# A change to a kernel

A Trainium2 kernel in raw Bass. Each change is traced through the code before it is run; then its result is given, and at the end why.

## The inputs

From the reference program:

~~~python
kernel_name = 'mk_recurrent_d1_jaxref_r8_bcf1b4'
_drawn_inputs = setup_inputs
def setup_inputs(seed: int=0):
    np.random.seed(seed)
    _w = jnp.asarray
    def _L0_attn_setup():
        import jax, jax.numpy as jnp
        import numpy as np
        import math
        B, T, D = (4, 512, 128)
        H, DK, DV, C = (8, 128, 128, 64)
        def _rms_norm(x, eps=1e-06):
            return x * jax.lax.rsqrt(jnp.mean(x * x, axis=-1, keepdims=True) + eps)
        key = jax.random.key(seed)
        ks = jax.random.split(key, 7)
        s = 0.02
        return {'x': jax.random.normal(ks[0], (B, T, D), jnp.float32), 'Wq': jax.random.normal(ks[1], (H * DK, D), jnp.float32) * s, 'Wk': jax.random.normal(ks[2], (H * DK, D), jnp.float32) * s, 'Wv': jax.random.normal(ks[3], (H * DV, D), jnp.float32) * s, 'Wg': jax.random.normal(ks[4], (H, D), jnp.float32) * s, 'bg': jnp.full((H,), 3.0, jnp.float32), 'Wo': jax.random.normal(ks[5], (D, H * DV), jnp.float32) * s, 'qk_gain': jnp.asarray(4.0, jnp.float32)}
    _L0_attn_in = _L0_attn_setup()
    def _L0_ffn_setup():
        import jax, jax.numpy as jnp
        import numpy as np
        DIM = 128
        def _reference_tuple_inner(x, W_r, W_k, W_v, mu_r, mu_k):
            B, T, C = x.shape
            x_prev = jnp.concatenate([jnp.zeros((B, 1, C), x.dtype), x[:, :-1, :]], axis=1)
            xr = mu_r * x + (1.0 - mu_r) * x_prev
            xk = mu_k * x + (1.0 - mu_k) * x_prev
            r = jax.nn.sigmoid(jnp.einsum('btc,dc->btd', xr, W_r))
            k = jnp.einsum('btc,dc->btd', xk, W_k)
            k_act = jnp.square(jax.nn.relu(k))
            out = r * jnp.einsum('btc,dc->btd', k_act, W_v)
            new_state = x[:, -1, :]
            return (out, new_state)
        key = jax.random.key(seed)
        ks = jax.random.split(key, 6)
        B, T, C = (8, 256, DIM)
        x = jax.random.normal(ks[0], (B, T, C), dtype=jnp.float32)
        s = 1.0 / np.sqrt(C)
        W_r = jax.random.uniform(ks[1], (C, C), jnp.float32, -s, s)
        W_k = jax.random.uniform(ks[2], (C, C), jnp.float32, -s, s)
        W_v = jax.random.uniform(ks[3], (C, C), jnp.float32, -s, s)
        mu_r = jax.random.uniform(ks[4], (C,), jnp.float32)
        mu_k = jax.random.uniform(ks[5], (C,), jnp.float32)
        return {'x': x, 'W_r': W_r, 'W_k': W_k, 'W_v': W_v, 'mu_r': mu_r, 'mu_k': mu_k}
    _L0_ffn_in = _L0_ffn_setup()
    _d = {'L0_attn_x': _L0_attn_in['x'], 'L0_attn_Wq': _L0_attn_in['Wq'], 'L0_attn_Wk': _L0_attn_in['Wk'], 'L0_attn_Wv': _L0_attn_in['Wv'], 'L0_attn_Wg': _L0_attn_in['Wg'], 'L0_attn_bg': _L0_attn_in['bg'], 'L0_attn_Wo': _L0_attn_in['Wo'], 'L0_attn_qk_gain': _L0_attn_in['qk_gain'], 'L0_ffn_W_r': _L0_ffn_in['W_r'], 'L0_ffn_W_k': _L0_ffn_in['W_k'], 'L0_ffn_W_v': _L0_ffn_in['W_v'], 'L0_ffn_mu_r': _L0_ffn_in['mu_r'], 'L0_ffn_mu_k': _L0_ffn_in['mu_k']}
    _x0 = _d['L0_attn_x']
    _d['L0_attn_x'] = jax.random.normal(jax.random.fold_in(jax.random.key(seed), 1), (16, 512, 128), dtype=_x0.dtype)
    del _x0
    return _d
def setup_inputs(seed=0):
    import zlib
    import numpy as np
    out = dict(_drawn_inputs(seed))
    spreads = {'L0_attn_bg': (3.0, 0.6)}
    factors = {'L0_attn_Wg': 42.917}
    for name, (base, spread) in spreads.items():
        noise = np.random.default_rng([zlib.crc32(name.encode()), seed]).standard_normal(out[name].shape)
        drawn = base * np.exp(spread * noise) if base else spread * noise
        out[name] = jnp.asarray(drawn.astype(out[name].dtype))
    for name, factor in factors.items():
        out[name] = (out[name] * factor).astype(out[name].dtype)
    return out
~~~

## The kernel

This version passes the check below. Parts that the changes do not touch are left out, as marked.

~~~python
from contextlib import ExitStack
import numpy as np
import concourse.bass as bass
from concourse import mybir
F32 = mybir.dt.float32
F32R = mybir.dt.float32r
BF16 = mybir.dt.bfloat16
ALU = mybir.AluOpType
ACT = mybir.ActivationFunctionType
AX = mybir.AxisListType
P = 128
CH = 64
BANK = 512
# ... lines 14 to 16 left out
def build(nc, x, Wq, Wk, Wv, Wg, bg, Wo, gain, Wr, Wkf, Wvf, mu_r, mu_k, out):
    NSEQ, T, D = x.shape
    H = Wg.shape[0]
    DK = Wq.shape[0] // H
    NT = T // P
    HW = H * D
    HB = BANK // D
    assert D == P and DK == P and T == BANK and H == 2 * HB and NT == 4 and NSEQ % 2 == 0
    SCALE = 1.0 / float(np.sqrt(DK))
    NR = 2 * H
    with ExitStack() as ctx:
# ... lines 28 to 31 left out
        def bank(name, n=1):
            return ctx.enter_context(nc.psum_tensor(name, [P, n * BANK], F32))
        def sem(name):
            return ctx.enter_context(nc.semaphore(name))
        wqk_in = sb("wqk_in", [P, 2 * H, D])
        wq_in, wk_in = wqk_in[:, 0:H, :], wqk_in[:, H:2 * H, :]
        wv_in = sb("wv_in", [P, H, D])
        wo_in = sb("wo_in", [P, HW])
        wg_in = sb("wg_in", [H, D])
        ffn_in = sb("ffn_in", [P, 3, D])
# ... lines 42 to 52 left out
        woT = sb("woT", [P, H, D])
        small_wT = sb("small_wT", [P, 3 * D + H])
        w_hi = sb("w_hi", [P, 3 * HW], F32R)
        w_lo = sb("w_lo", [P, 3 * HW], F32R)
        a_hi = sb("a_hi", [P, HW], F32R)
        a_lo = sb("a_lo", [P, HW], F32R)
        xs = pair("xs", [P, NT, D])
# ... lines 60 to 63 left out
        xn = pair("xn", [P, NT, D])
        xT = pair("xT", [P, 1 + T])
        xT_hi = pair("xT_hi", [P, T], F32R)
# ... lines 67 to 78 left out
        gT = pair("gT", [P, T])
# ... lines 80 to 83 left out
        decay = pair("decay", [P, 2, NT, H])
        q_decay = pair("q_decay", [P, NT, H, 2])
        sgT = sb("sgT", [P, T])
        y = sb("y", [P, NT, D])
# ... lines 88 to 94 left out
        partsT = pair("partsT", [P, P], BF16)
        vp = pair("vp", [P, HW])
# ... lines 97 to 107 left out
        state = sb("state", [P, H, D])
        PJ = [bank("PJ0"), bank("PJ1")]
        SC = bank("SC", 2)
        BK = [bank("BK0"), bank("BK1")]
        OUT = bank("OUT")
        MI = bank("MI")
        SCh = SC[:, :].rearrange("p (h s) -> p h s", h=H)
        MI16 = MI[:, :].bitcast(BF16)
# ... lines 116 to 142 left out
        decay_ready = sem("decay_ready")
# ... lines 144 to 157 left out
        gT_ready = sem("gT_ready")
        proj_filled = sem("proj_filled")
        proj_read = sem("proj_read")
# ... lines 161 to 165 left out
        partsT_filled = sem("partsT_filled")
        partsT_ready = sem("partsT_ready")
# ... lines 168 to 183 left out
        attT_filled = sem("attT_filled")
        attT_ready = sem("attT_ready")
        cross_done = sem("cross_done")
        av_done = sem("av_done")
        incr_filled = sem("incr_filled")
        state_ready = sem("state_ready")
        sg_ready = sem("sg_ready")
        outT_filled = sem("outT_filled")
        y_ready = sem("y_ready")
        block = ctx.enter_context(nc.Block())
        def need(eng, s, n):
# ... lines 195 to 211 stand in the diff
            with eng.Fori(1, NSEQ // 2 - 1) as i:
                run(i * 2, 0, False)
                run(i * 2 + 1, 1, False)
            run(NSEQ - 2, 0, False)
            run(NSEQ - 1, 1, True)
        SPLIT_JOBS = (0, 1, 2, 3, 7, 8, 9, 10)
        def split_dst(n, hi):
            cols = {0: 0, 1: BANK, 2: HW, 3: HW + BANK, 9: 2 * HW, 10: 2 * HW + BANK}
            if n in cols:
                t, c = (w_hi if hi else w_lo), cols[n]
            else:
                t, c = (a_hi if hi else a_lo), (n - 7) * BANK
            return t[:, c:c + BANK]
        @block.sync
        def _(sp):
# ... lines 227 to 232 left out
            for n, w in enumerate((Wr, Wkf, Wvf)):
# ... lines 234 to 239 left out
            def run(s, par, last):
                known = isinstance(s, int)
                if not (known and s + 2 >= NSEQ):
# ... lines 243 to 251 left out
            sp.wait_ge(y_ready, NSEQ)
            sp.dma_start(out[NSEQ - 1].rearrange("(j p) d -> p j d", p=P), y[:, :, :]).then_inc(y_out, 16)
            sp.wait_ge(y_out, 16 * NSEQ)
        NWEIGHTS = 16 * 12
        @block.tensor
        def _(pe):
# ... lines 258 to 260 left out
            for n in range(11):
                need(pe, setup_read, n - 1)
                pb = PJ[n % 2]
                if n < 4:
                    w = (wq_in, wk_in)[n // 2]
                    for i in range(HB):
                        last = pe.transpose(pb[:, i * D:(i + 1) * D], w[:, (n % 2) * HB + i, :], ident[:, :])
                elif n < 6:
                    for i in range(HB):
                        h = (n - 4) * HB + i
                        last = pe.transpose(pb[:, i * D:(i + 1) * D], wo_in[:, h * D:(h + 1) * D], ident[:, :])
                elif n == 6:
                    for i in range(3):
                        pe.transpose(pb[:, i * D:(i + 1) * D], ffn_in[:, i, :], ident[:, :])
                    last = pe.transpose(pb[:, 3 * D:3 * D + H], wg_in[:, :], ident[0:H, 0:H])
                elif n < 9:
                    for i in range(HB):
                        h = (n - 7) * HB + i
                        last = pe.matmul(pb[:, i * D:(i + 1) * D], wq_in[:, h, :], wk_in[:, h, :],
                                         start=True, stop=True)
                else:
                    for i in range(HB):
                        h = (n - 9) * HB + i
                        last = pe.matmul(pb[:, i * D:(i + 1) * D], wv_in[:, h, :], woT[:, h, :],
# ... lines 285 to 291 left out
            def z_stage(s, par):
                pe.wait_ge(xhi_ready, s + 1)
                for j in range(NT):
                    last = pe.matmul(MI[:, j * H:(j + 1) * H], xT[par][:, 1 + j * P:1 + (j + 1) * P],
                                     small_wT[:, 3 * D:3 * D + H], start=True, stop=True)
# ... lines 297 to 303 left out
            def r_stage(s):
                pe.wait_ge(decay_ready, s + 1)
                pe.wait_ge(xrk_ready, s + 1)
                pe.matmul(MI[:, :], small_wT[:, 0:D], xr[:, :], start=True, stop=True).then_inc(r_filled, 1)
            def k_stage(s):
                pe.wait_ge(rexp_ready, s + 1)
                pe.matmul(MI[:, :], small_wT[:, D:2 * D], xk[:, :], start=True, stop=True).then_inc(k_filled, 1)
            def v_stage(s):
                pe.wait_ge(kact_ready, s + 1)
                pe.wait_ge(partsT_ready, s * NT + 2)
                pe.matmul(MI[:, :], small_wT[:, 2 * D:3 * D], k_act[:, :], start=True, stop=True)\
                    .then_inc(v_filled, 1)
            def product(n, pb, hi_lo_pairs):
                need(pe, proj_read, n - 1)
                for i, (lhsT, rhs) in enumerate(hi_lo_pairs):
                    last = pe.matmul(pb[:, :], lhsT, rhs, start=(i == 0), stop=(i == len(hi_lo_pairs) - 1))
                last.then_inc(proj_filled, 1)
            def p_stage(s, par, hs, first_job):
                pe.wait_ge(xlo_ready, s + 1)
                for i, h in enumerate(hs):
                    cols = slice(h * D, (h + 1) * D)
                    product(first_job + i, PJ[h % 2], [(a_hi[:, cols], xT_hi[par][:, :]), (a_hi[:, cols], xT_lo[par][:, :]),
# ... lines 326 to 334 stand in the diff
                    last = pe.matmul(dst[:, i * P:(i + 1) * P], pick[:, j0 + i, :], partsT[b % 2][:, :],
                                     start=True, stop=True)
                return last
            def turn(b, g):
                pe.wait_ge(att_a_ready, g + 1)
                pe.wait_ge(att_b_ready, g + 1)
                for half in range(2):
                    for h in range(half * HB, (half + 1) * HB):
                        last = pe.transpose(SC[:, h * P:(h + 1) * P], att[b][:, h, :], ident[:, :])
# ... lines 344 to 350 stand in the diff
                    if h % HB == 0:
                        pe.wait_ge(attT_ready, g * 2 + 1 + h // HB)
                    last = pe.matmul(OUT[:, j * P:(j + 1) * P], vp[j % 2][:, h * D:(h + 1) * D],
                                     attT[j % 2][:, h, :], start=(j == 0 and h == 0), stop=(h == H - 1))
                last.then_inc(av_done, 1)
            def finish(s):
                pe.wait_ge(sg_ready, s + 1)
                for j in range(NT):
                    last = pe.transpose(OUT[:, j * P:(j + 1) * P], sgT[:, j * P:(j + 1) * P], ident[:, :])
                last.then_inc(outT_filled, 1)
            pe.wait_ge(setup_read, 11)
            xT_stage(0, 0)
            z_stage(0, 0)
            gate_stage(0)
# ... lines 365 to 371 stand in the diff
                    nxt = not (last_s and j == NT - 1)
                    np_, nj = (par, j + 1) if j < NT - 1 else (1 - par, 0)
                    if nxt:
                        if j == NT - 1:
                            pe.wait_ge(xlo_ready, s + 2)
                        project(np_, nj, job(s, j, 0), (0,))
                    pe.wait_ge(parts_ready, g + 1)
                    if j == 0:
                        pe.wait_ge(krelu_ready, s + 1)
                        need(pe, partsT_ready, g)
                    elif j == 2:
                        if last_s:
                            pe.wait_ge(ffn_ready, s + 1)
                        else:
                            pe.wait_ge(xhi_ready, s + 2)
                    elif j == 3 and not last_s:
                        pe.wait_ge(decay_ready, s + 2)
                    else:
# ... lines 390 to 402 stand in the diff
                    elif not (isinstance(s, int) and s == 0):
                        attend(s - 1, 1 - par, NT - 1)
                    for half in range(2):
                        spread(SC[:, half * BANK:(half + 1) * BANK], H + half * HB, j).then_inc(krms_filled, 1)
# ... lines 407 to 420 stand in the diff
                                  mask[:, :, :].rearrange("p h s -> p (h s)"), start=True, stop=False)
                    for half in range(2):
                        pe.wait_ge(pq_ready, g * 2 + half + 1)
                        for h in range(half * HB, (half + 1) * HB):
                            last = pe.matmul(SC[:, h * P:(h + 1) * P], p_q[j % 2][:, h, :],
                                             xT[par][:, 1 + j * P:1 + (j + 1) * P], start=False,
                                             stop=(h % HB == HB - 1))
# ... lines 428 to 433 stand in the diff
                                pe.wait_ge(pdec_ready, s * 6 + 2 * (j - 1) + h // HB + 1)
                            last = pe.matmul(OUT[:, j * P:(j + 1) * P], state[:, h, :], p_dec[:, h, :],
                                             start=(h == 0), stop=False)
                        last.then_inc(cross_done, 1)
                    if j == 3 and not last_s:
                        k_stage(s + 1)
                    if j < NT - 1:
                        for half in range(2):
                            pe.wait_ge(vscaled_ready, s * 6 + 2 * j + half + 1)
                            pe.matmul(BK[half][:, :], xn[par][:, j, :],
# ... lines 444 to 458 stand in the diff
            finish(NSEQ - 1)
        @block.scalar
        def _(act):
            for n in SPLIT_JOBS:
                act.wait_ge(setup_filled, n + 1)
                act.activation(split_dst(n, True), PJ[n % 2][:, :], ACT.Copy).then_inc(setup_hi, 1)
            def norm_stage(s):
                act.wait_ge(var_ready, s + 1)
                act.activation(ln_var[:, :], mean_var[:, :, 1], ACT.Ln, bias=eps[:, 0:1]).then_inc(lnvar_done, 1)
                act.wait_ge(lnvar_done, s + 1)
                act.activation(rstd[:, :], ln_var[:, :], ACT.Exp, scale=-0.5).then_inc(rstd_ready, 1)
            def xT_stage(s, par):
                act.wait_ge(xT_filled, s + 1)
                act.activation(xT[par][:, 1:1 + T], MI[:, :], ACT.Copy).then_inc(xT_ready, 1)
                act.activation(xT_hi[par][:, :], MI[:, :], ACT.Copy).then_inc(xhi_ready, 1)
            def mix_stage(s, par):
                act.wait_ge(xT_ready, s + 1)
                act.wait_ge(small_ready, 2)
                need(act, xrk_ready, s)
                act.activation(mix_r[:, :], xT[par][:, 0:T], ACT.Copy, scale=one_minus_mu[:, 0:1]).then_inc(mix_ready, 1)
                act.activation(mix_k[:, :], xT[par][:, 0:T], ACT.Copy, scale=one_minus_mu[:, 1:2]).then_inc(mix_ready, 1)
# ... lines 480 to 484 left out
            def decay_stage(s, par):
# ... lines 486 to 488 left out
                act.activation(decay[par][:, :, :, :].rearrange("p k j h -> p (k j h)"), MI[:, n:3 * n], ACT.Exp)\
                    .then_inc(decay_ready, 1)
            def r_stage(s):
                act.wait_ge(r_filled, s + 1)
                need(act, rone_done, s)
                act.activation(r_exp[:, :], MI[:, :], ACT.Exp, scale=-1.0).then_inc(rexp_ready, 1)
# ... lines 495 to 503 left out
            def p_stage(s, par, hs, first_job):
                for i, h in enumerate(hs):
                    act.wait_ge(proj_filled, first_job + i + 1)
                    act.activation(p_raw[par][:, h, :], PJ[h % 2][:, :], ACT.Copy).then_inc(proj_read, 1)
            def squares(b, first_job, k):
                act.wait_ge(proj_filled, first_job + k + 1)
                for i in range(HB):
                    last = act.activation(squared[:, k * HB + i, :], PJ[k % 2][:, i * D:(i + 1) * D], ACT.Square,
                                          accum_out=ssq[b][:, k * HB + i:k * HB + i + 1])
                last.then_inc(proj_read, 1)
            def rms_stage(b, first_job, count):
                act.wait_ge(proj_read, first_job + 4)
                act.activation(ln_ms[:, :], ssq[b][:, :], ACT.Ln, bias=eps[:, 1:2], scale=1.0 / DK)\
                    .then_inc(lnms_done, 1)
                act.wait_ge(lnms_done, count)
# ... lines 519 to 527 stand in the diff
            norm_stage(0)
            xT_stage(0, 0)
            mix_stage(0, 0)
            gate_log_stage(0)
            decay_stage(0, 0)
            r_stage(0)
# ... lines 534 to 542 stand in the diff
                    act.activation(attT[b][:, half * HB:(half + 1) * HB, :],
                                   SCh[:, half * HB:(half + 1) * HB, :], ACT.Copy).then_inc(attT_ready, 1)
            def run(s, par, last_s):
                for j in range(NT):
                    g = s * NT + j
                    nxt = not (last_s and j == NT - 1)
                    nb = (j + 1) % 2
                    if nxt:
                        squares(nb, job(s, j, 0), 0)
                    if not (isinstance(s, int) and s == 0 and j == 0):
                        attT_stage(nb, g - 1)
                    if nxt:
                        squares(nb, job(s, j, 0), 1)
                    for half in range(2):
                        act.wait_ge(krms_filled, g * 2 + half + 1)
                        act.activation(k_rms[j % 2][:, half * BANK:(half + 1) * BANK],
                                       SC[:, half * BANK:(half + 1) * BANK], ACT.Copy).then_inc(krms_ready, 1)
                    if nxt:
                        squares(nb, job(s, j, 0), 2)
                    if j == 0 and not last_s:
                        norm_stage(s + 1)
                    if j == 2 and not last_s:
                        mix_stage(s + 1, 1 - par)
                    if j == 3 and not last_s:
                        r_stage(s + 1)
                    if nxt:
# ... lines 569 to 591 stand in the diff
        def _(dve):
            dve.memset(eps[:, 0:1], LN_EPS)
            dve.memset(eps[:, 1:2], RMS_EPS).then_inc(small_ready, 1)
            dve.memset(parts[:, :], 0.0)
            for b in range(2):
                dve.memset(xT[b][:, 0:1], 0.0)
                dve.memset(att[b][:, :, :], 0.0)
                dve.memset(q_decay[b][:, :, :, 0], 1.0)
            dve.memset(span[:, :, :], 0.0).then_inc(zeroed, 1)
            dve.wait_ge(zeroed, 1)
            dve.memset(span[0:CH, 0, :], 1.0)
# ... lines 603 to 605 left out
            dve.tensor_scalar(one_minus_mu[:, :], mu[:, :], -1.0, 1.0, ALU.mult, ALU.add).then_inc(small_ready, 1)
# ... lines 607 to 616 left out
            def norm_stage(s, par):
                dve.wait_ge(var_ready, s + 1)
                dve.wait_ge(rstd_ready, s + 1)
                for j in range(NT):
                    last = dve.tensor_scalar(xn[par][:, j, :], xs[par][:, j, :], mean_var[:, j, 0:1],
                                             rstd[:, j:j + 1], ALU.subtract, ALU.mult)
                last.then_inc(xn_ready, 1)
            def xlo_stage(s, par):
                dve.wait_ge(xhi_ready, s + 1)
                dve.tensor_tensor(xT_lo[par][:, :], xT[par][:, 1:1 + T], xT_hi[par][:, :].bitcast(F32),
                                  ALU.subtract).then_inc(xlo_ready, 1)
            def mix_stage(s, par):
                dve.wait_ge(mix_ready, s * 2 + 2)
                need(dve, k_filled, s)
                dve.scalar_tensor_tensor(xr[:, :], xT[par][:, 1:1 + T], mu[:, 0:1], mix_r[:, :], ALU.mult, ALU.add)
                dve.scalar_tensor_tensor(xk[:, :], xT[par][:, 1:1 + T], mu[:, 1:2], mix_k[:, :], ALU.mult, ALU.add)\
                    .then_inc(xrk_ready, 1)
            def z_stage(s):
                dve.wait_ge(z_filled, s + 1)
                dve.tensor_tensor(zb[:, :, :], MI[:, 0:NT * H].rearrange("p (j h) -> p j h", j=NT),
                                  bg_all[:, :].rearrange("p (o h) -> p o h", o=1).broadcast_to([P, NT, H]), ALU.add)\
                    .then_inc(zb_done, 1)
                dve.wait_ge(zb_done, s + 1)
                dve.scalar_tensor_tensor(z_neg[:, :, :], zb[:, :, :], -1.0, zb[:, :, :], ALU.mult, ALU.min)\
# ... lines 641 to 646 left out
            def r_stage(s, half):
                if half == 0:
                    dve.wait_ge(rexp_ready, s + 1)
                    need(dve, ffn_ready, s)
                    dve.tensor_scalar(r_sig[:, :], r_exp[:, :], 1.0, None, ALU.add).then_inc(rone_done, 1)
                    dve.wait_ge(rone_done, s + 1)
                t = slice(half * HALF, (half + 1) * HALF)
                dve.reciprocal(r_sig[:, t], r_sig[:, t]).then_inc(rsig_done, 1)
            def v_stage(s):
                dve.wait_ge(v_filled, s + 1)
                dve.wait_ge(rsig_done, s * 2 + 2)
                dve.tensor_tensor(ffn[:, :], MI[:, :], r_sig[:, :], ALU.mult).then_inc(ffn_ready, 1)
            def f_stage(s, half):
                if half == 0:
                    dve.wait_ge(fexp_ready, s + 1)
                    dve.tensor_scalar(f_exp[:, :], f_exp[:, :], 1.0, None, ALU.add).then_inc(fone_done, 1)
# ... lines 663 to 665 left out
            def silu_stage(s, par):
                dve.wait_ge(fsig_done, s * 2 + 2)
                dve.tensor_tensor(gT[par][:, :], ffn[:, :], f_exp[:, :], ALU.mult).then_inc(gT_ready, 1)
            def split_factors(step, b, count):
                if step == 0:
                    dve.wait_ge(rms_ready, count)
                    dve.tensor_scalar(rms[b][:, 0:H], rms[b][:, 0:H], gain_all[:, 0:1], None, ALU.mult)\
                        .then_inc(gained, 1)
                elif step == 1:
                    dve.wait_ge(gained, count)
                    need(dve, partsT_filled, count - 1)
                    dve.tensor_copy(parts[:, 0:NR], rms[b][:, :]).then_inc(split_step, 1)
                elif step == 2:
                    dve.wait_ge(split_step, count * 4 - 3)
                    dve.tensor_tensor(res1[:, :], rms[b][:, :], parts[:, 0:NR], ALU.subtract).then_inc(split_step, 1)
                elif step == 3:
                    dve.wait_ge(split_step, count * 4 - 2)
                    dve.tensor_copy(parts[:, NR:2 * NR], res1[:, :]).then_inc(split_step, 1)
                elif step == 4:
                    dve.wait_ge(split_step, count * 4 - 1)
                    dve.tensor_tensor(res2[:, :], res1[:, :], parts[:, NR:2 * NR], ALU.subtract)\
                        .then_inc(split_step, 1)
# ... lines 688 to 693 stand in the diff
                dve.wait_ge(setup_filled, n + 1)
                if n in SPLIT_JOBS:
                    dve.wait_ge(setup_hi, SPLIT_JOBS.index(n) + 1)
                    last = dve.tensor_tensor(split_dst(n, False), PJ[n % 2][:, :], split_dst(n, True).bitcast(F32),
                                             ALU.subtract)
                elif n < 6:
                    last = dve.tensor_copy(woT[:, (n - 4) * HB:(n - 3) * HB, :].rearrange("p h d -> p (h d)"),
                                           PJ[n % 2][:, :])
                else:
                    last = dve.tensor_copy(small_wT[:, :], PJ[n % 2][:, 0:3 * D + H])
                last.then_inc(setup_read, 1)
            norm_stage(0, 0)
            xlo_stage(0, 0)
            z_stage(0)
            gate_stage(0)
            mix_stage(0, 0)
# ... lines 710 to 735 stand in the diff
                        r_stage(s, 1)
                    if j == 1:
                        if not last_s:
                            norm_stage(s + 1, 1 - par)
                        v_stage(s)
                    if j == 2:
                        if not last_s:
                            xlo_stage(s + 1, 1 - par)
# ... lines 744 to 811 stand in the diff
                return v[:, :].rearrange("p (h o) -> p h o", o=1).broadcast_to([P, H, CH])
            sequences(dve, run)
            dve.wait_ge(av_done, NSEQ * NT)
            dve.wait_ge(gT_ready, NSEQ)
            dve.tensor_tensor(sgT[:, :], OUT[:, :], gT[1][:, :], ALU.mult).then_inc(sg_ready, 1)
            dve.wait_ge(outT_filled, NSEQ)
            dve.wait_ge(residual_in, 16 * NSEQ)
            dve.tensor_tensor(y_flat, OUT[:, :], y_flat, ALU.add).then_inc(y_ready, 1)
        @block.gpsimd
        def _(pool):
            pool.memset(ident[:, :], 0.0)
# ... lines 823 to 838 left out
                    .then_inc(pick_ready, 1)
            def run(s, par, last_s):
                for j in range(NT):
                    g = s * NT + j
                    b = j % 2
                    if j == 0:
                        pool.wait_ge(decay_ready, s + 1)
                    need(pool, att_b_ready, g)
                    if j < NT - 1:
                        pool.wait_ge(rms_ready, g + 1)
                        need(pool, incr_filled, s * 6 + 2 * j)
# ... lines 850 to 856 stand in the diff
                            pool.tensor_tensor(
                                v_scaled[:, cs].rearrange("p (h d) -> p h d", h=HB),
                                vp[b][:, cs].rearrange("p (h d) -> p h d", h=HB),
                                v_scale[:, hs].rearrange("p (h o) -> p h o", o=1).broadcast_to([P, HB, D]),
                                ALU.mult).then_inc(vscaled_ready, 1)
                    if j > 0:
                        need(pool, cross_done, s * 3 + j - 1)
                        for half in range(2):
                            pool.wait_ge(pq_ready, g * 2 + half + 1)
                            hs = slice(half * HB, (half + 1) * HB)
                            pool.tensor_tensor(
# ... lines 868 to 870 left out
                                .broadcast_to([P, 2 * HB, CH]), ALU.mult).then_inc(pdec_ready, 1)
# ... lines 872 to 876 left out
                    pool.tensor_tensor(att[b][CH:P, :, CH:P], own[b][CH:P, :, :],
                                       inv_total[b][CH:P, :].rearrange("p (h o) -> p h o", o=1)
                                       .broadcast_to([CH, H, CH]), ALU.mult).then_inc(att_b_ready, 1)
# ... lines 880 to 898 left out
~~~

## The check

Each version is built for the chip and then run in the instruction-level simulator with its race detector on. The run must end, and the outputs must be finite and agree with the reference within bounds. A version can fail by a data race, a semaphore race, a deadlock, NaN or inf, wrong values, a read of memory that it has not written, or a refusal by the build. The simulator fills memory that was never written with NaN and refuses most reads of bytes that still belong to an earlier tile.

## Change 1, to the kernel above

~~~diff
--- before.py
+++ after.py
@@ -195,17 +195,19 @@
             if not (isinstance(n, int) and n <= 0):
                 eng.wait_ge(s, n)
         def job(s, j, k):
-            return 2 * HB + 6 + s * 32 + (0, 6, 12, 22)[j] + k
-        def tile_job(s, j, k):
+            return H + 6 + s * 32 + (0, 6, 12, 22)[j] + k
+        def v_at(j):
+            return 4 if j < 2 else 6
+        def p_at(i):
+            return (4, 5, 8, 9)[i]
+        def v_jobs(s, j):
             if j > 0:
-                return job(s, j - 1, k)
+                return job(s, j - 1, v_at(j - 1)) + 2
             if isinstance(s, int) and s == 0:
-                return 2 * HB + k
-            return job(s - 1, NT - 1, k)
-        def p_job(s, h):
-            if isinstance(s, int) and s == 0:
-                return h
-            return job(s - 1, 2 + h // HB, 6 + h % HB)
+                return H + 6
+            return job(s - 1, NT - 1, v_at(NT - 1)) + 2
+        def p_heads(j, i):
+            return range((j - 2) * HB + i, (j - 2) * HB + i + 2)
         def sequences(eng, run):
             run(0, 0, False)
             run(1, 1, False)
@@ -326,9 +328,9 @@
                                             (a_lo[:, cols], xT_hi[par][:, :])])
             def project(par, j, first_job, ks):
                 t = slice(j * P, (j + 1) * P)
-                for k in ks:
+                for i, k in enumerate(ks):
                     cols = slice(k * BANK, (k + 1) * BANK)
-                    product(first_job + k, PJ[k % 2], [(xT_hi[par][:, t], w_hi[:, cols]), (xT_hi[par][:, t], w_lo[:, cols]),
+                    product(first_job + i, PJ[k % 2], [(xT_hi[par][:, t], w_hi[:, cols]), (xT_hi[par][:, t], w_lo[:, cols]),
                                             (xT_lo[par][:, t], w_hi[:, cols])])
             def spread(dst, j0, b):
                 for i in range(HB):
@@ -344,7 +346,7 @@
                     last.then_inc(attT_filled, 1)
             def attend(s, par, j):
                 g = s * NT + j
-                pe.wait_ge(proj_read, tile_job(s, j, 5) + 1)
+                pe.wait_ge(proj_read, v_jobs(s, j))
                 if j == 0:
                     need(pe, y_ready, s)
                 for h in range(H):
@@ -365,7 +367,7 @@
             r_stage(0)
             k_stage(0)
             p_stage(0, 0, range(H), 0)
-            project(0, 0, 2 * HB, range(6))
+            project(0, 0, H, range(6))
             def run(s, par, last_s):
                 for j in range(NT):
                     g = s * NT + j
@@ -390,13 +392,13 @@
                         pe.wait_ge(partsT_ready, g)
                     pe.transpose(MI16[:, 0:P], parts[:, :], ident16[:, :]).then_inc(partsT_filled, 1)
                     if nxt:
-                        project(np_, nj, job(s, j, 0), (1,))
+                        project(np_, nj, job(s, j, 1), (1,))
                     if not (isinstance(s, int) and s == 0 and j == 0):
                         turn((j + 1) % 2, g - 1)
                     pe.wait_ge(partsT_ready, g + 1)
-                    if j > 0:
-                        pe.wait_ge(state_ready, s * 6 + 2 * j)
                     for half in range(2):
+                        if j > 0:
+                            pe.wait_ge(state_ready, s * 6 + 2 * j - 1 + half)
                         spread(BK[half][:, :], half * HB, j).then_inc(qrms_filled, 1)
                     if j > 0:
                         attend(s, par, j - 1)
@@ -407,14 +409,14 @@
                     if j == 1:
                         v_stage(s)
                     if nxt:
-                        project(np_, nj, job(s, j, 0), (2,))
+                        project(np_, nj, job(s, j, 2), (2,))
                     if j == 2 and not last_s:
                         z_stage(s + 1, 1 - par)
                     if j == 3 and not last_s:
                         pe.wait_ge(partsT_ready, g + 1)
                         r_stage(s + 1)
                     if nxt:
-                        project(np_, nj, job(s, j, 0), (3,))
+                        project(np_, nj, job(s, j, 3), (3,))
                     for half in range(2):
                         pe.wait_ge(krms_ready, g * 2 + half + 1)
                         pe.matmul(SC[:, half * BANK:(half + 1) * BANK], ident16[:, :],
@@ -428,6 +430,8 @@
                         last.then_inc(scores_filled, 1)
                     if j == 0 and not (isinstance(s, int) and s == 0):
                         finish(s - 1)
+                    if j >= 2 and not last_s:
+                        p_stage(s + 1, 1 - par, p_heads(j, 0), job(s, j, p_at(0)))
                     if j > 0:
                         for h in range(H):
                             if h % HB == 0:
@@ -444,15 +448,14 @@
                                       v_scaled[:, half * BANK:(half + 1) * BANK], start=True, stop=True)\
                                 .then_inc(incr_filled, 1)
                     if nxt:
-                        project(np_, nj, job(s, j, 0), (4, 5))
+                        project(np_, nj, job(s, j, v_at(j)), (4, 5))
                     if j == 1 and not last_s:
                         pe.wait_ge(ffn_ready, s + 1)
                         xT_stage(s + 1, 1 - par)
                     if j == 2 and not last_s:
                         gate_stage(s + 1)
-                        p_stage(s + 1, 1 - par, range(HB), job(s, j, 6))
-                    if j == 3 and not last_s:
-                        p_stage(s + 1, 1 - par, range(HB, H), job(s, j, 6))
+                    if j >= 2 and not last_s:
+                        p_stage(s + 1, 1 - par, p_heads(j, 2), job(s, j, p_at(2)))
             sequences(pe, run)
             turn(1, NSEQ * NT - 1)
             attend(NSEQ - 1, 1, NT - 1)
@@ -519,9 +522,9 @@
                 act.activation(rms[b][:, :], ln_ms[:, :], ACT.Exp, scale=-0.5).then_inc(rms_ready, 1)
             def v_stage(b, first_job, tiles_done):
                 need(act, av_done, tiles_done)
-                for k in (4, 5):
-                    act.wait_ge(proj_filled, first_job + k + 1)
-                    act.activation(vp[b][:, (k - 4) * BANK:(k - 3) * BANK], PJ[k % 2][:, :], ACT.Copy)\
+                for i in range(2):
+                    act.wait_ge(proj_filled, first_job + i + 1)
+                    act.activation(vp[b][:, i * BANK:(i + 1) * BANK], PJ[i][:, :], ACT.Copy)\
                         .then_inc(proj_read, 1)
             act.preload_act_table_set("natural_log_exp_and_others")
             act.wait_ge(small_ready, 2)
@@ -534,9 +537,9 @@
             k_stage(0)
             p_stage(0, 0, range(H), 0)
             for k in range(4):
-                squares(0, 2 * HB, k)
-            rms_stage(0, 2 * HB, 1)
-            v_stage(0, 2 * HB, 0)
+                squares(0, H, k)
+            rms_stage(0, H, 1)
+            v_stage(0, H + 4, 0)
             def attT_stage(b, g):
                 for half in range(2):
                     act.wait_ge(attT_filled, g * 2 + half + 1)
@@ -569,23 +572,25 @@
                         squares(nb, job(s, j, 0), 3)
                     if j == 2 and not last_s:
                         gate_log_stage(s + 1)
+                    if nxt:
+                        rms_stage(nb, job(s, j, 0), g + 2)
+                    if j >= 2 and not last_s:
+                        p_stage(s + 1, 1 - par, p_heads(j, 0), job(s, j, p_at(0)))
                     if j == 3 and not last_s:
                         k_stage(s + 1)
-                    if nxt:
-                        rms_stage(nb, job(s, j, 0), g + 2)
-                        v_stage(nb, job(s, j, 0), g)
                     act.wait_ge(shifted_ready, g + 1)
                     act.activation(own[j % 2][:, :, :], own[j % 2][:, :, :], ACT.Exp, scale=SCALE)\
                         .then_inc(exp_ready, 1)
+                    if nxt:
+                        v_stage(nb, job(s, j, v_at(j)), g)
                     if j == 1 and not last_s:
                         xT_stage(s + 1, 1 - par)
                     if j == 1:
                         f_stage(s)
                     if j == 2 and not last_s:
                         decay_stage(s + 1, 1 - par)
-                        p_stage(s + 1, 1 - par, range(HB), job(s, j, 6))
-                    if j == 3 and not last_s:
-                        p_stage(s + 1, 1 - par, range(HB, H), job(s, j, 6))
+                    if j >= 2 and not last_s:
+                        p_stage(s + 1, 1 - par, p_heads(j, 2), job(s, j, p_at(2)))
             sequences(act, run)
             attT_stage(1, NSEQ * NT - 1)
         @block.vector
@@ -688,6 +693,25 @@
                 else:
                     dve.wait_ge(split_step, count * 4)
                     dve.tensor_copy(parts[:, 2 * NR:3 * NR], res2[:, :]).then_inc(parts_ready, 1)
+            def partsT_stage(b, count):
+                dve.wait_ge(partsT_filled, count)
+                dve.tensor_copy(partsT[b][:, :], MI16[:, 0:P]).then_inc(partsT_ready, 1)
+            def state_update(s, par, j, half):
+                if half == 0:
+                    dve.wait_ge(decay_ready, s + 1)
+                    if j > 0:
+                        dve.wait_ge(state_ready, s * 6 + 2 * j)
+                dve.wait_ge(incr_filled, s * 6 + 2 * j + half + 1)
+                if j == 0:
+                    last = dve.tensor_copy(state[:, half * HB:(half + 1) * HB, :].rearrange("p h d -> p (h d)"),
+                                           BK[half][:, :])
+                else:
+                    for i in range(HB):
+                        h = half * HB + i
+                        last = dve.scalar_tensor_tensor(
+                            state[:, h, :], state[:, h, :], decay[par][:, 0, j, h:h + 1],
+                            BK[half][:, i * D:(i + 1) * D], ALU.mult, ALU.add)
+                last.then_inc(state_ready, 1)
             y_flat = y[:, :, :].rearrange("p j d -> p (j d)")
             norm_stats(0, 0, 16)
             for n in range(11):
@@ -710,26 +734,25 @@
             for step in range(6):
                 split_factors(step, 0, 1)
             r_stage(0, 0)
+            partsT_stage(0, 1)
             def run(s, par, last_s):
                 first = isinstance(s, int) and s == 0
                 for j in range(NT):
                     g = s * NT + j
                     b = j % 2
                     nxt = not (last_s and j == NT - 1)
-                    dve.wait_ge(partsT_filled, g + 1)
-                    dve.tensor_copy(partsT[b][:, :], MI16[:, 0:P]).then_inc(partsT_ready, 1)
-                    if j == 0 and not first:
-                        dve.wait_ge(av_done, g)
-                        dve.wait_ge(gT_ready, s)
-                        dve.tensor_tensor(sgT[:, :], OUT[:, :], gT[1 - par][:, :], ALU.mult).then_inc(sg_ready, 1)
                     if j == 0:
-                        dve.wait_ge(proj_read, p_job(s, H - 1) + 1)
+                        dve.wait_ge(proj_read, H if first else job(s - 1, NT - 1, p_at(3)) + 1)
                     for half in range(2):
                         dve.wait_ge(qrms_filled, g * 2 + half + 1)
                         hs = slice(half * HB, (half + 1) * HB)
                         dve.tensor_tensor(p_q[b][:, hs, :], p_raw[par][:, hs, j * P:(j + 1) * P],
                                           BK[half][:, :].rearrange("p (h t) -> p h t", h=HB), ALU.mult)\
                             .then_inc(pq_ready, 1)
+                    if j == 0 and not first:
+                        dve.wait_ge(av_done, g)
+                        dve.wait_ge(gT_ready, s)
+                        dve.tensor_tensor(sgT[:, :], OUT[:, :], gT[1 - par][:, :], ALU.mult).then_inc(sg_ready, 1)
                     if j == 0:
                         if not last_s:
                             norm_stats(s + 1, 1 - par, x_loads(s, par))
@@ -744,68 +767,57 @@
                             z_stage(s + 1)
                         f_stage(s, 0)
                     if j == 3:
+                        if not last_s:
+                            mix_stage(s + 1, 1 - par)
                         f_stage(s, 1)
                     dve.wait_ge(krms_ready, g * 2 + 2)
                     dve.wait_ge(scores_filled, g * 2 + 2)
                     kr = k_rms[b][:, :].rearrange("p (h s) -> p h s", h=H)
+                    if nxt:
+                        split_factors(0, (j + 1) % 2, g + 2)
                     dve.tensor_tensor(own[b][0:CH, :, :], SCh[0:CH, :, 0:CH], kr[0:CH, :, 0:CH], ALU.mult)
+                    if nxt:
+                        split_factors(1, (j + 1) % 2, g + 2)
                     dve.tensor_tensor(own[b][CH:P, :, :], SCh[CH:P, :, CH:P], kr[CH:P, :, CH:P], ALU.mult)\
                         .then_inc(own_ready, 1)
                     if nxt:
-                        split_factors(0, (j + 1) % 2, g + 2)
+                        split_factors(2, (j + 1) % 2, g + 2)
                     dve.wait_ge(own_ready, g + 1)
                     dve.tensor_reduce(top[:, :], own[b][:, :, :], AX.X, ALU.max).then_inc(top_done, 1)
                     if nxt:
-                        split_factors(1, (j + 1) % 2, g + 2)
+                        split_factors(3, (j + 1) % 2, g + 2)
                     dve.wait_ge(top_done, g + 1)
                     dve.tensor_tensor(own[b][:, :, :], own[b][:, :, :], over(top), ALU.subtract)\
                         .then_inc(shifted_ready, 1)
                     if nxt:
-                        split_factors(2, (j + 1) % 2, g + 2)
+                        split_factors(4, (j + 1) % 2, g + 2)
                     dve.tensor_tensor(att[b][CH:P, :, 0:CH], SCh[CH:P, :, 0:CH], kr[CH:P, :, 0:CH], ALU.mult)
                     if j == 2 and not last_s:
                         gate_stage(s + 1)
                     if nxt:
-                        split_factors(3, (j + 1) % 2, g + 2)
+                        split_factors(5, (j + 1) % 2, g + 2)
                     dve.wait_ge(exp_ready, g + 1)
                     dve.tensor_reduce(total[:, :], own[b][:, :, :], AX.X, ALU.add).then_inc(total_done, 1)
-                    if nxt:
-                        split_factors(4, (j + 1) % 2, g + 2)
                     dve.wait_ge(total_done, g + 1)
                     dve.reciprocal(inv_total[b][:, :], total[:, :]).then_inc(inv_ready, 1)
-                    if nxt:
-                        split_factors(5, (j + 1) % 2, g + 2)
                     dve.wait_ge(inv_ready, g + 1)
                     dve.tensor_tensor(att[b][0:CH, :, 0:CH], own[b][0:CH, :, :], over(inv_total[b])[0:CH, :, :],
                                       ALU.mult).then_inc(att_a_ready, 1)
-                    if j == 2 and not last_s:
-                        mix_stage(s + 1, 1 - par)
-                    if j == 3:
-                        silu_stage(s, par)
-                        if not last_s:
-                            r_stage(s + 1, 0)
+                    if j < NT - 1:
+                        state_update(s, par, j, 0)
+                    if nxt:
+                        partsT_stage((j + 1) % 2, g + 2)
+                    if j < NT - 1:
+                        state_update(s, par, j, 1)
                     if j == 0 and not first:
                         dve.wait_ge(outT_filled, s)
                         dve.wait_ge(residual_in, s * 16)
                         dve.tensor_tensor(y_flat, OUT[:, :], y_flat, ALU.add)\
                             .then_inc(y_ready, 1)
-                    if j < NT - 1:
-                        dve.wait_ge(decay_ready, s + 1)
-                        for half in range(2):
-                            dve.wait_ge(incr_filled, s * 6 + 2 * j + half + 1)
-                            if j == 0:
-                                last = dve.tensor_copy(
-                                    state[:, half * HB:(half + 1) * HB, :].rearrange("p h d -> p (h d)"),
-                                    BK[half][:, :])
-                            else:
-                                if half == 0:
-                                    dve.wait_ge(state_ready, s * 6 + 2 * j)
-                                for i in range(HB):
-                                    h = half * HB + i
-                                    last = dve.scalar_tensor_tensor(
-                                        state[:, h, :], state[:, h, :], decay[par][:, 0, j, h:h + 1],
-                                        BK[half][:, i * D:(i + 1) * D], ALU.mult, ALU.add)
-                            last.then_inc(state_ready, 1)
+                    if j == 3:
+                        silu_stage(s, par)
+                        if not last_s:
+                            r_stage(s + 1, 0)
             def x_loads(s, par):
                 return s * 8 + (16 if par == 0 else 24)
             def over(v):
@@ -850,7 +862,7 @@
                         pool.tensor_tensor(v_scale[:, :], rms[b][:, H:NR], decay[par][:, 1, j, :], ALU.mult)\
                             .then_inc(vscale_done, 1)
                         pool.wait_ge(vscale_done, s * 3 + j + 1)
-                        pool.wait_ge(proj_read, tile_job(s, j, 5) + 1)
+                        pool.wait_ge(proj_read, v_jobs(s, j))
                         for half in range(2):
                             hs = slice(half * HB, (half + 1) * HB)
                             cs = slice(half * BANK, (half + 1) * BANK)
~~~

### Trace

1. Hunks in order.
 - Helpers: `job` is rebased on `H` (H == 2*HB == 8, so the same 14). `v_at`, `p_at`, `v_jobs` and `p_heads` are new, and `tile_job` and `p_job` go.
 - PE `project`: numbered by `first_job + i`; still PJ[k % 2].
 - PE `attend`: waits `v_jobs`.
 - PE run: the BK spread waits `state_ready` per half. The p heads split into two pairs at j=2 and j=3, with the V projection (4,5) between them at `v_at(j)`.
 - ACT `v_stage`: takes the V job itself.
 - ACT run: rms and the first p pair come before the exp; V comes after it; the second p pair comes last.
 - DVE: `partsT_stage` and `state_update` become functions. partsT moves to the end of the previous tile, sgT after p_q, mix to j=3, and the split steps, y and silu are reordered.
 - Pool: waits `v_jobs`.

2. Job numbering, middle sequence s=1. The base is 14+32 = 46.
 - j=0 uses 46..49 for k=0..3 and 50,51 for V. j=1 uses 52..57.
 - j=2 starts at 58: k=0..3 are 58..61, p heads 0,1 are `p_at(0)`=4 → 62 and 63, V at `v_at(2)`=6 → 64,65, and heads 2,3 at 8 → 66,67.
 - j=3 starts at 68 and ends at 77. The next base is 78 = 14+64.
 - PE issue order equals job order, and the banks alternate PJ0, PJ1 throughout (k=3 on PJ1, head 0 on PJ0, head 1 on PJ1, V 4 on PJ0). ACT consumes in the same order. No gap for a middle sequence.

3. First trip. `p_stage(0, 0, range(H), 0)` is jobs 0..7 and `project(0, 0, H, range(6))` is 8..13. ACT's `v_stage(0, H + 4, 0)` waits for fills 13 and 14. `v_jobs(0,0)` = 14, all prologue reads. For s=1, `job(0, 3, 6) + 2` = 14+22+8 = 44, which is job 43, V's second, read. That agrees.

4. Last sequence, s=15, `last_s` True. The base is 14+480 = 494. Do the numbers still close when the p jobs vanish?
 - j=0: 494..499. j=1: 500..505. Both are complete, since `v_at` is 4.
 - j=2: `nxt = not (last_s and j == NT - 1)` is True. Jobs 506..509 are issued for k=0..3. `if j >= 2 and not last_s` skips p heads 0,1, so 510 and 511 are never issued.
 - Then `project(np_, nj, job(s, j, v_at(j)), (4, 5))` has first_job = 494+12+6 = 512. `v_at` has no case for the last sequence.
 - `product` begins with `need(pe, proj_read, n - 1)`, so PE waits `proj_read >= 511`.

5. Who can raise `proj_read` to 511? The printed increments are ACT's, in `p_stage`, `squares` and `v_stage`, one per job. After `squares(nb, job(s, j, 0), 3)` reads job 509 the count is 510. ACT's `p_stage` is skipped by the same `not last_s`. The next is `v_stage(nb, job(s, j, v_at(j)), g)`, which waits `proj_filled >= 513` while PE has filled 510. PE waits on ACT for 511 and ACT on PE for 513: neither can move. The removed version used `job(s, j, 0)` with offsets 4,5 for V and put p after it, so its missing jobs lay at the end, where nothing later waited on them.

6. Could an earlier fault come first? PSUM BK: `pe.wait_ge(state_ready, s * 6 + 2 * j - 1 + half)`. For j=1, s=0: half 0 needs 1 and half 1 needs 2. `state_update` increments once per half, after reading BK[half], so BK0 is free at 1. The cross matmul's reads of `state` follow both waits on PE's queue. Ordered.

7. MI and partsT. `partsT_stage((j + 1) % 2, g + 2)` waits `partsT_filled` g+2, which PE produces early in tile j+1. Is there a cycle? PE first needs `parts_ready` g+2, from DVE step 5, issued earlier; and for tile 2 of a middle sequence `xhi_ready`, from ACT's xT_stage in tile 1, which follows PE's wait on `ffn_ready`, a DVE `v_stage` of tile 1 that comes earlier in DVE's tile. For tile 3, `decay_ready` needs DVE's z and gate stages of tile 2, also earlier. For the next tile 0, `krelu_ready` needs k_stage, which waits `rexp_ready` from ACT; no later DVE work enters. Half 1 of `state_update` follows partsT, and PE asks for it only after `partsT_ready`. No cycle. The slot partsT[(j+1)%2] was last read by the k-side spread of tile j-1, which precedes the new transpose on PE; matmuls complete in program order, so the fill orders the overwrite.

8. The moved mix stage: PE's `r_stage(s + 1)` at j=3 waits `xrk_ready`, and DVE's mix now precedes its `krms_ready` wait in that tile. ACT supplies `mix_ready` at j=2. It closes.

9. Split factors start before `own`. Step 0 waits `rms_ready` g+2, and ACT now issues rms before its `shifted_ready` wait, so DVE is served. Consecutive steps wait on `gained` and `split_step`, each one behind. No race on rms, parts, res1 or res2 is apparent here.

10. OUT: sgT reads it after `av_done` g, and `finish(s - 1)` overwrites it after `sg_ready`. y reads it after `outT_filled`, and `attend` with j=0 waits `y_ready` before its writes. It is still ordered after the moves, and the partsT fill for tile 1 precedes that attend on PE, so y being later blocks nothing.

11. vp: ACT overwrites vp[nb] after `av_done` g, which covers tile j-1. Pool's read of that buffer fed `vscaled_ready`, which PE awaited for tile j-1's increment well before V's new fill. Ordered. The omitted Pool and setup lines are not judged.

12. Weighing. The early sequences show consistent job numbers and ordered hand-offs. The last sequence certainly stops on every schedule: at s=15, j=2, PE needs `proj_read` 511 with 510 available, and ACT needs `proj_filled` 513 with 510 available. The build unrolls this final `run`, but nothing printed rejects it, so the halt should appear as a deadlock. A data race on one of the reordered reads is the lesser possibility.

Verdict before the run: it deadlocks (chance of passing: 3 in 100).

### Result

The version deadlocked.

~~~text
DeadlockException: Deadlock detected!
simulate(): machine quiescent with 36 timeline(s) still parked — deadlock:
  core 0 I-137: parked on SemWait { wait: SyncWait { sync_type: semaphore, id: 177, ant_name: Some("y_ready"), wait_mode: sem_ge_imm, wait_value: Some(16), wait_reg: None }, receive_overhead_ns: 0 }
  core 0 I-2941: parked on SemWait { wait: SyncWait { sync_type: semaphore, id: 145, ant_name: Some("proj_read"), wait_mode: sem_ge_imm, wait_value: Some(511), wait_reg: None }, receive_overhead_ns: 29 }
  core 0 I-4480: parked on SemWait { wait: SyncWait { sync_type: semaphore, id: 144, ant_name: Some("proj_filled"), wait_mode: sem_ge_imm, wait_value: Some(513), wait_reg: None }, receive_overhead_ns: 8 }
[cut]
~~~

## Trying a fix

Steps 4 and 5 found it: `proj_read` parked at 511 (I-2941) is PE's wait, `proj_filled` at 513 (I-4480) ACT's; `y_ready` 16 is sync's final wait on `y_ready`. `v_at` must give 4 in the last sequence, also in `v_jobs`, whose 514 for `attend` would otherwise exceed 512.

~~~diff
--- before.py
+++ after.py
@@ -197,14 +197,14 @@
         def job(s, j, k):
             return H + 6 + s * 32 + (0, 6, 12, 22)[j] + k
-        def v_at(j):
-            return 4 if j < 2 else 6
+        def v_at(s, j):
+            return 4 if j < 2 or (isinstance(s, int) and s == NSEQ - 1) else 6
         def p_at(i):
             return (4, 5, 8, 9)[i]
         def v_jobs(s, j):
             if j > 0:
-                return job(s, j - 1, v_at(j - 1)) + 2
+                return job(s, j - 1, v_at(s, j - 1)) + 2
             if isinstance(s, int) and s == 0:
                 return H + 6
-            return job(s - 1, NT - 1, v_at(NT - 1)) + 2
+            return job(s - 1, NT - 1, v_at(s - 1, NT - 1)) + 2
         def p_heads(j, i):
             return range((j - 2) * HB + i, (j - 2) * HB + i + 2)
@@ -449,5 +449,5 @@
                                 .then_inc(incr_filled, 1)
                     if nxt:
-                        project(np_, nj, job(s, j, v_at(j)), (4, 5))
+                        project(np_, nj, job(s, j, v_at(s, j)), (4, 5))
                     if j == 1 and not last_s:
                         pe.wait_ge(ffn_ready, s + 1)
@@ -583,5 +583,5 @@
                         .then_inc(exp_ready, 1)
                     if nxt:
-                        v_stage(nb, job(s, j, v_at(j)), g)
+                        v_stage(nb, job(s, j, v_at(s, j)), g)
                     if j == 1 and not last_s:
                         xT_stage(s + 1, 1 - par)
~~~

In sequence 15, tile 2, V becomes jobs 510 and 511: PE needs `proj_read` 510 and 511, ACT needs `proj_filled` 511 and 512, and the last `attend` needs 512. Looped sequences have a non-int `s` and keep 6, as do 0, 1 and 14. The risk is a race among the reordered stages, or a left-out line that the moved rms or partsT stages upset. The recounted hand-offs close, so a pass is likely. Chance of passing: 86 in 100.

The patched version passed the check.

The pass confirms that the last sequence now ends and that its results agree; the patched version was not run on a chip. It cures the fault and gives up no overlap or moved stage. One slip in the forecast: "PE needs `proj_read` 510 and 511" is false, since `need(pe, proj_read, n - 1)` gives 509 and 510 for jobs 510 and 511.

## Why change 1 failed

The rule comes from the code: a wait on a count needs that many increments, so the job numbers may have no gap in front of a job that is still issued. Before the change V stood ahead of the p jobs, and skipping those left nothing behind the gap. A chip would hang too (not run), since the printed increments stand behind the two waits; the Trainium skill's hang guide lists unsatisfiable semaphore waits as a usual cause.

The trace in hindsight. The trace's verdict was right, and steps 4 and 5 decided it. Step 5's account of the removed order also holds: V stood at offsets 4 and 5, with p after it at 6.

Steps 6 to 10 found the reordered reads ordered; the patched version keeps those moves and passed, which settles them for the simulator only. Steps 7 and 9 rest partly on stages whose lines are left out, and step 11 set the omitted Pool and setup lines aside.

To carry over. When jobs are renumbered by position and some are skipped in the last iteration, recount that iteration: a skipped job with a later one behind it leaves a hole that counted semaphore waits cannot cross.
